# A change to a kernel

A Trainium2 kernel in raw Bass. Each change is traced through the code before it is run; then its result is given, and at the end why.

## The inputs

From the reference program:

~~~python
kernel_name = 'mk_xattn_seq_d1_seqx_r8_1af5b7'
_drawn_inputs = setup_inputs
def setup_inputs(seed: int=0):
    np.random.seed(seed)
    _w = jnp.asarray
    def _rec_inputs():
        import jax
        import jax.numpy as jnp
        _rk = jax.random.key(seed)
        x = -0.0002928 + 1 * jax.random.normal(jax.random.fold_in(_rk, 1), (16, 100, 128), jnp.float32)
        _lenS = 100 - jax.random.randint(jax.random.fold_in(_rk, 7), (16,), 0, max(1, 100 // 4) + 1, jnp.int32)
        _lenS2 = 1444 - jax.random.randint(jax.random.fold_in(_rk, 8), (16,), 0, max(1, 1444 // 4) + 1, jnp.int32)
        _ctx_1024P = jax.random.normal(jax.random.fold_in(_rk, 11), (16, 16, 128), jnp.float32)
        _ctx_1024c = jax.random.dirichlet(jax.random.fold_in(_rk, 511), 0.3 * jnp.ones((16,), jnp.float32), (16, 1444))
        _ctx_1024t = jnp.einsum('bsk,bkd->bsd', _ctx_1024c, _ctx_1024P)
        _ctx_1024t = _ctx_1024t * jax.lax.rsqrt(jnp.mean(jnp.square(_ctx_1024t)) + 1e-12) * 0.953939
        ctx_1024 = -1.39393e-06 + 0.999914 * (_ctx_1024t + 0.3 * jax.random.normal(jax.random.fold_in(_rk, 611), (16, 1444, 128), jnp.float32))
        return (x, ctx_1024)
    x, ctx_1024 = _rec_inputs()
    def _L0_xattn_setup():
        import jax, jax.numpy as jnp
        import numpy as np
        NUM_HEADS = 16
        NEG = jnp.float32(-2 ** 32 + 1)
        key = jax.random.key(seed)
        ks = jax.random.split(key, 6)
        B, S, D = (2, 256, 128)
        init = (2.0 / (D + D)) ** 0.5
        return {'queries': jax.random.normal(ks[0], (B, S, D), jnp.float32), 'keys': jax.random.normal(ks[1], (B, S, D), jnp.float32), 'values': jax.random.normal(ks[2], (B, S, D), jnp.float32), 'Wq': jax.random.normal(ks[3], (D, D), jnp.float32) * init, 'bq': jnp.zeros((D,), jnp.float32), 'Wk': jax.random.normal(ks[4], (D, D), jnp.float32) * init, 'bk': jnp.zeros((D,), jnp.float32), 'Wv': jax.random.normal(ks[5], (D, D), jnp.float32) * init, 'bv': jnp.zeros((D,), jnp.float32)}
    _L0_xattn_all = _L0_xattn_setup()
    _L0_xattn_in = {k: v for k, v in _L0_xattn_all.items() if k in ('Wq', 'bq', 'Wk', 'bk', 'Wv', 'bv')}
    del _L0_xattn_all
    return {'x': x, 'ctx_1024': ctx_1024, 'L0_xattn_Wq': _L0_xattn_in['Wq'], 'L0_xattn_bq': _L0_xattn_in['bq'], 'L0_xattn_Wk': _L0_xattn_in['Wk'], 'L0_xattn_bk': _L0_xattn_in['bk'], 'L0_xattn_Wv': _L0_xattn_in['Wv'], 'L0_xattn_bv': _L0_xattn_in['bv']}
def setup_inputs(seed=0):
    import zlib
    import numpy as np
    out = dict(_drawn_inputs(seed))
    spreads = {'L0_xattn_bq': (0.0, 0.8), 'L0_xattn_bk': (0.0, 2.0), 'L0_xattn_bv': (0.0, 0.1)}
    factors = {}
    for name, (base, spread) in spreads.items():
        noise = np.random.default_rng([zlib.crc32(name.encode()), seed]).standard_normal(out[name].shape)
        drawn = base * np.exp(spread * noise) if base else spread * noise
        out[name] = jnp.asarray(drawn.astype(out[name].dtype))
    for name, factor in factors.items():
        out[name] = (out[name] * factor).astype(out[name].dtype)
    return out
~~~

## The kernel

This version passes the check below. Parts that the changes do not touch are left out, as marked.

~~~python
from contextlib import ExitStack
import concourse.bass as bass
from concourse import mybir
F32 = mybir.dt.float32
F32R = mybir.dt.float32r
I32 = mybir.dt.int32
ALU = mybir.AluOpType
ACT = mybir.ActivationFunctionType
AX = mybir.AxisListType
P = 128
BANK = 512
SLOTS = 4
HEADS = 16
QUAD = 4
PAIR = 2
VCOLS = 32
TILE = 64
SCORE_SLOTS = 3
PROB_SLOTS = 6
LEAD = 3
BOUND_LIMIT = 60.0
DEN_FLOOR = 1e-30
WARM_UPS = 9
NEG = float(2 ** 32)
# ... lines 25 to 36 left out
):
    B, SQ, D = x.shape
    SK = ctxT.shape[2]
    DH = D // HEADS
    SCALE = 1.0 / DH ** 0.5
    KT = -(-SK // P)
    SKP = KT * P
    QUADS = HEADS // QUAD
    PAIRS = HEADS // PAIR
    HALVES = 2
    HALF_PAIRS = PAIRS // HALVES
    HALF_QUADS = QUADS // HALVES
    UNITS = KT * HALVES
    TILES = P // TILE
    TILE_HEADS = QUAD // TILES
    TCOLS = TILE_HEADS * SQ
    QCOLS = QUAD * SQ
    PCOLS = PAIR * SQ
    VW = D + 1
    VGROUP = 3
    VGROUPS = KT // VGROUP
    KCHUNKS = SKP // BANK
    QB = 4
    QGROUPS = B // QB
    assert D == P and DH * QUAD == 32 and VGROUP * VW <= BANK and HALF_PAIRS * VCOLS == P
    assert UNITS % SCORE_SLOTS == 0 and UNITS % PROB_SLOTS == 0 and B % 2 == 0 and B % QB == 0
    assert LEAD == SCORE_SLOTS and UNITS % LEAD == 0
    assert QB * SQ <= BANK and 2 * QB * SQ <= SK and QGROUPS <= QUADS and QCOLS <= BANK and HALVES * PCOLS <= BANK
    EARLY_UNITS = VGROUPS // HALF_QUADS
    CYCLE = LEAD
    CYCLES = UNITS // CYCLE
    Q_BANKS = (0, 5, 6, 7)
    K_BANKS = (1, 2, 3)
    V_BANKS = (0, 1, 2, 3)
    Q_SPREAD_BANK = 4
    K_SPREAD_BANKS = (4, 5, 6, 7)
    assert SLOTS * DH == 32 and TILES in (1, HALF_QUADS) and HALF_QUADS * QCOLS == HALF_PAIRS * PCOLS
    REPLICAS = SLOTS * QUADS
    Q_HIGH, Q_LOW, K_HIGH, K_LOW = range(4)
    ctx = ExitStack()
    with ctx:
        def sb(name, shape, dt=F32):
            return ctx.enter_context(nc.sbuf_tensor(name, shape, dt))
        def sem(name):
            return ctx.enter_context(nc.semaphore(name))
# ... lines 82 to 89 left out
        ident = sb("ident", [P, P])
# ... lines 91 to 105 left out
        keep = sb("keep", [P, KT])
        values = sb("values", [P, 2, KT, PAIRS, VCOLS])
        probs = sb("probs", [P, PROB_SLOTS, HALF_QUADS, QCOLS])
        o_sb = sb("o_sb", [P, HALVES * PCOLS])
        inv_den = sb("inv_den", [SQ, HALVES * PAIR, HALF_PAIRS])
        o_norm = sb("o_norm", [SQ, D])
        x_sb = sb("x_sb", [SQ, B, D])
        q_sum = sb("q_sum", [SQ, B])
        q_mask = sb("q_mask", [SQ, B])
# ... lines 115 to 124 left out
        g_mask = probs[:].rearrange("p a b c -> p (a b c)")[:, 0:SKP]
        g_scores = probs[:].rearrange("p a b c -> p (a b c)")[0:SQ, SKP:2 * SKP]
        g_probsT = values[:, 1].rearrange("p a b c -> p (a b c)")[:, 0:KT * P].rearrange("p (n q) -> p n q", q=P)
        g_query = o_sb[:, 0:SQ]
        g_out = o_norm
        g_stat = sb("g_stat", [SQ, 4])
        xT_sb = values[:, 1].rearrange("p a b c -> p (a b c)")[:, 0:B * SQ]
        q_high = k_parts[:, 1, 0:QGROUPS, 0:QB * SQ]
        q_low = k_parts[:, 1, 0:QGROUPS, QB * SQ:2 * QB * SQ]
        psum = ctx.enter_context(nc.psum_tensor("psum", [P, SCORE_SLOTS * HALF_QUADS + 2, BANK], F32))
        scores_ps = psum[:, 0:SCORE_SLOTS * HALF_QUADS, :].rearrange("p (a b) c -> p a b c", b=HALF_QUADS)
        o_ps = psum[:, SCORE_SLOTS * HALF_QUADS, :]
        work_ps = psum[:, SCORE_SLOTS * HALF_QUADS + 1, :]
        first_xT_loaded = sem("first_xT_loaded")
        xT_loaded = sem("xT_loaded")
        wq_loaded = sem("wq_loaded")
        bq_loaded = sem("bq_loaded")
# ... lines 142 to 147 left out
        pads_zeroed = sem("pads_zeroed")
# ... lines 149 to 161 left out
        first_k_selected = sem("first_k_selected")
        first_k_spread = sem("first_k_spread")
        q_replicated = sem("q_replicated")
        q_masked = sem("q_masked")
        first_projected = sem("first_projected")
        first_evacuated = sem("first_evacuated")
        work_filled = sem("work_filled")
        work_free = sem("work_free")
# ... lines 170 to 181 left out
        o_copied = sem("o_copied")
        den_read = sem("den_read")
        den_inverted = sem("den_inverted")
        o_half_normed = sem("o_half_normed")
        out_ready = sem("out_ready")
        out_stored = sem("out_stored")
        bound_made = sem("bound_made")
# ... lines 189 to 192 left out
        path_chosen = sem("path_chosen")
        g_loaded = sem("g_loaded")
# ... lines 195 to 207 left out
        g_out_made = sem("g_out_made")
        g_stored = sem("g_stored")
        FIRST_WORKS = KCHUNKS + VGROUPS + KCHUNKS
        WORKS = VGROUPS + 1 + KCHUNKS
        def works_before(b):
            if isinstance(b, int) and b == 0:
                return 0
            skipped = KCHUNKS if isinstance(b, int) and b == B - 1 else 0
            return FIRST_WORKS + WORKS * (b - 1) - skipped
        def pairs_loop(eng, first, last, body):
            with nc.Fori(0, (last - first) // 2, engines=[eng.engine], hint_back_edge=True) as i:
                for k in range(2):
                    body(first + k + 2 * i, (first + k) % 2)
        def general_path(eng, body, after=lambda: None):
            eng.wait_ge(path_chosen, 1)
            passed = eng.value_load(bounded[0:1, 0:1], min_val=0, max_val=B)
            with eng.If(passed < B):
                with nc.Fori(0, B, engines=[eng.engine]) as b:
                    body(b)
                after()
        def row(ap, b):
            return ap[b] if isinstance(b, int) else ap[bass.ds(b, 1)].rearrange("a p n -> (a p) n")
        def x_rows(b):
            return x_sb[:, b, :] if isinstance(b, int) else x_sb[:, bass.ds(b, 1), :].rearrange("q a d -> q (a d)")
        block = ctx.enter_context(nc.Block())
        @block.sync
        def _(sp):
            def load_keys(b, parity):
                sp.dma_start(keyT[:, parity, 0:SK], row(ctxT, b)).then_inc(key_loaded[parity], 16)
            def replicate(parity, source, slots):
                for t in range(QUADS):
                    for s in slots:
                        sp.dma_start(k_parts[s:P:SLOTS, parity, t, 0:SK].bitcast(F32),
                                     source[t:P:QUADS, :].bitcast(F32)).then_inc(k_replicated, 16)
            def spread_keys(b, parity):
                sp.wait_ge(k_high_ready, b + 1)
                replicate(parity, k_high, (0, 2))
                sp.wait_ge(k_low_ready, b + 1)
                replicate(parity, k_low, (1, 3))
            def store(b):
                sp.wait_ge(out_ready, b + 1)
                sp.dma_start(row(out, b), x_rows(b)).then_inc(out_stored, 16)
            sp.dma_start(wk_sb[:], Wk).then_inc(wk_loaded, 16)
            for c in range(KCHUNKS):
                end = min((c + 1) * BANK, SK)
# ... lines 253 to 258 left out
            for ready, count, source, slots in ((q_relued, 2 * QGROUPS, q_high, (0, 1)), (q_split, 3, q_low, (2, 3))):
                sp.wait_ge(ready, count)
                for t in range(QUADS):
                    for n in slots:
                        sp.dma_start(
                            query_rep[n:P:SLOTS, t, :].rearrange("p (g n) -> p g n", n=QB * SQ).bitcast(F32),
                            source[t:P:QUADS].bitcast(F32)).then_inc(q_replicated, 16)
            sp.wait_ge(first_evacuated, KCHUNKS + VGROUPS)
            load_keys(2, 0)
            sp.wait_ge(first_q_selected, 1)
            sp.wait_ge(q_replicated, 16 * REPLICAS)
            spread_keys(1, 1)
            sp.wait_ge(work_filled, KCHUNKS + VGROUPS)
            load_keys(3, 1)
            sp.wait_ge(scores_ready, UNITS)
            spread_keys(2, 0)
            def batch(b, parity, load=True, spread=True):
                if load:
                    sp.wait_ge(work_filled, works_before(b) + VGROUPS)
                    load_keys(b + 3, 1 - parity)
                if spread:
                    sp.wait_ge(scores_ready, UNITS * (b + 1))
                    spread_keys(b + 2, parity)
                store(b - 1)
            pairs_loop(sp, 1, B - 3, batch)
            batch(B - 3, (B - 3) % 2, load=False)
            store(B - 3)
            store(B - 2)
            store(B - 1)
            sp.wait_ge(out_stored, 16 * B)
            def general(b):
                sp.dma_start(x_rows(b), row(x, b)).then_inc(g_loaded, 16)
                sp.dma_start(keyT[:, 0, 0:SK], row(ctxT, b)).then_inc(g_loaded, 16)
                sp.wait_ge(g_out_made, b + 1)
                sp.dma_start(row(out, b), g_out[:]).then_inc(g_stored, 16)
            general_path(sp, general, lambda: sp.wait_ge(g_stored, 16 * B))
        @block.gpsimd
        def _(pool):
            selected = selectors[:].bitcast(F32)
            nc.gpsimd.memset(selected, 0.0).then_inc(selecting, 1)
            pool.wait_ge(selecting, 1)
            for kind, copies in ((Q_HIGH, slice(0, 2)), (Q_LOW, slice(2, 4)),
# ... lines 301 to 319 left out
            pool.wait_ge(ident_ready, 2)
            nc.gpsimd.memset(values[:, 0, :, :, PAIR * DH + 1:], 0.0).then_inc(values_zeroed, 1)
            nc.gpsimd.memset(k_parts[:, :, :, SK:SKP].bitcast(F32), 0.0).then_inc(pads_zeroed, 1)
            pool.wait_ge(q_projected, QGROUPS)
            nc.gpsimd.memset(values[:, 1, :, :, PAIR * DH + 1:], 0.0).then_inc(values_zeroed, 1)
        @block.scalar
        def _(act):
# ... lines 327 to 358 left out
            def batch(b, parity):
                for u in range(UNITS):
                    act.wait_ge(scores_ready, UNITS * b + u + 1)
                    if not isinstance(b, int) or b > 0 or u >= PROB_SLOTS:
                        act.wait_ge(pv_done, UNITS * b + u + 1 - PROB_SLOTS)
                    nc.scalar.activation(probs[:, u % PROB_SLOTS], scores_ps[:, u % SCORE_SLOTS, :, 0:QCOLS],
                                         ACT.Exp, scale=SCALE).then_inc(probs_ready, 1)
# ... lines 366 to 368 left out
            def general(b):
                with nc.Fori(0, HEADS, engines=[act.engine]) as h:
                    n = b * HEADS + h
                    act.wait_ge(g_masked, 4 * n + 4)
                    nc.scalar.activation(g_scores[:, 0:SK], g_scores[:, 0:SK], ACT.Exp, bias=g_stat[:, 1:2],
                                         accum_out=g_stat[:, 2:3]).then_inc(g_exped, 1)
            general_path(act, general)
        @block.tensor
        def _(pe):
            def work(index):
                if not isinstance(index, int) or index > 0:
                    pe.wait_ge(work_free, index)
# ... lines 381 to 389 left out
                    mm = nc.tensor.matmul(bank[m:m + VCOLS, n * VW:(n + 1) * VW],
                                          keyT[:, parity, at + m:at + m + VCOLS], wv_sb[:], start=True, stop=True)
                return mm
            def transpose_outputs():
                for n in range(HALVES * PAIR):
                    mm = nc.tensor.transpose(work_ps[0:SQ, n * P:(n + 1) * P], o_sb[:, n * SQ:(n + 1) * SQ],
                                             ident[:])
                return mm
            def prepare(b, parity, k, index):
                if k == 0:
                    pe.wait_ge(key_loaded[parity], 8 * (b - parity) + 16 * parity)
                work(index)
                if k < KCHUNKS:
                    mm = project_keys(work_ps, parity, k)
                else:
                    for n in range(VGROUP):
                        mm = project_values(work_ps, parity, k - KCHUNKS, n)
                mm.then_inc(work_filled, 1)
# ... lines 408 to 428 left out
            def value_products(b, parity, u):
                kt, half = divmod(u, HALVES)
                if u == 0:
                    pe.wait_ge(v_ready, (KT + 1) * (b + 1))
                    if not isinstance(b, int) or b > 0:
                        pe.wait_ge(o_copied, b)
                pe.wait_ge(probs_ready, UNITS * b + u + 1)
                for c in range(HALF_PAIRS):
                    n, tile = divmod(c, TILES)
                    mm = nc.tensor.matmul(
                        o_ps[c * VCOLS:(c + 1) * VCOLS, half * PCOLS:(half + 1) * PCOLS],
                        values[:, parity, kt, half * HALF_PAIRS + c, :],
                        probs[:, u % PROB_SLOTS, tile, n * PCOLS:(n + 1) * PCOLS],
                        start=(u == 0), stop=(kt == KT - 1), skip_group_check=True)
                mm.then_inc(pv_done, 1)
            NEXT, AFTER = 1, 2
            OUTPUTS = (-1, 0)
            KEYS = tuple((c, AFTER) for c in range(KCHUNKS))
            VALUES = tuple((KCHUNKS + g, NEXT) for g in range(VGROUPS))
            SIDE_WORK = tuple((step,) for step in VALUES + KEYS + (OUTPUTS,))
            FIRST_SIDE_WORK = (((0, NEXT), (1, NEXT)), ((2, NEXT),), *((step,) for step in VALUES), KEYS[0:2], KEYS[2:])
            LAST_SIDE_WORK = ((), (OUTPUTS,)) + ((),) * (CYCLES - 2)
            assert CYCLES == len(SIDE_WORK) == len(FIRST_SIDE_WORK) == len(LAST_SIDE_WORK)
            def batch(b, parity, first=False, last=False, keys=True):
                used = works_before(b)
                side = FIRST_SIDE_WORK if first else LAST_SIDE_WORK if last else SIDE_WORK
                def next_scores(u):
                    if u < UNITS:
                        scores(b, parity, u)
                    elif not last:
                        scores(b + 1, 1 - parity, u - UNITS)
                def side_work(step):
                    nonlocal used
                    k, ahead = step
                    if step == OUTPUTS:
                        work(used)
                        pe.wait_ge(o_copied, b)
                        transpose_outputs().then_inc(work_filled, 1)
                        used = used + 1
                    elif keys or ahead == NEXT:
                        prepare(b + ahead, (parity + ahead) % 2, k, used)
                        used = used + 1
                for cycle in range(CYCLES):
                    units = range(cycle * CYCLE, (cycle + 1) * CYCLE)
                    for step in side[cycle][:-1]:
                        side_work(step)
                    for u in units:
                        next_scores(u + LEAD)
                    for step in side[cycle][-1:]:
                        side_work(step)
                    if last and cycle == CYCLES // 2:
                        check_batches(used)
                    if last and cycle == CYCLES // 2 + 1:
                        count_batches()
                    for u in units:
                        value_products(b, parity, u)
                return used
# ... lines 486 to 558 left out
            batch(B - 3, (B - 3) % 2)
            batch(B - 2, (B - 2) % 2, keys=False)
            used = batch(B - 1, 1, last=True)
            pe.wait_ge(path_chosen, 1)
            pe.wait_ge(o_copied, B)
            transpose_outputs().then_inc(work_filled, 1)
            def general(b):
                pe.wait_ge(g_loaded, 32 * (b + 1))
                for c in range(KCHUNKS):
                    nc.tensor.matmul(psum[:, c, :], wk_mixed[:], keyT[:, 0, c * BANK:(c + 1) * BANK],
                                     start=True, stop=True)
                    nc.tensor.matmul(psum[:, KCHUNKS + c, :], ones[:], keyT[:, 0, c * BANK:(c + 1) * BANK],
                                     start=True, stop=True).then_inc(g_projected, 1)
                pe.wait_ge(g_keys_made, 3 * (b + 1))
                for kt in range(KT):
                    c, n = divmod(kt, BANK // P)
                    nc.tensor.matmul(psum[:, c, n * P:(n + 1) * P], keyT[:, 0, kt * P:(kt + 1) * P],
                                     wv_sb[:, 0:D], start=True, stop=True).then_inc(g_values_projected, 1)
                with nc.Fori(0, HEADS, engines=[pe.engine]) as h:
                    n = b * HEADS + h
                    pe.wait_ge(g_prepared, 2 * (b + 1))
                    pe.wait_ge(g_query_made, n + 1)
                    for c in range(KCHUNKS):
                        mm = nc.tensor.matmul(psum[0:SQ, c, :], g_query, g_keys[:, c * BANK:(c + 1) * BANK],
                                              start=True, stop=True)
                    mm.then_inc(g_scored, 1)
                    pe.wait_ge(g_exped, n + 1)
                    for kt in range(KT):
                        c, m = divmod(kt, BANK // P)
                        mm = nc.tensor.transpose(psum[:, KCHUNKS + c, m * P:m * P + SQ],
                                                 g_scores[:, kt * P:(kt + 1) * P], ident[0:SQ, 0:SQ])
                    mm.then_inc(g_transposed, 1)
                    pe.wait_ge(g_copied, n + 1)
                    for kt in range(KT):
                        mm = nc.tensor.matmul(work_ps[0:SQ, 0:DH], g_probsT[:, kt, 0:SQ],
                                              g_values[:, kt, bass.ds(h * DH, DH)],
                                              start=(kt == 0), stop=(kt == KT - 1))
                    mm.then_inc(g_summed, 1)
            general_path(pe, general)
        @block.vector
        def _(dve):
            v = nc.vector
            def read_keys(b, c, index, before=True):
                end = min((c + 1) * BANK, SK)
                filled, free, bank = (work_filled, work_free, work_ps) if before else \
                    (first_projected, first_evacuated, psum[:, K_BANKS[c], :])
                if c == 0 and before:
                    dve.wait_ge(k_high_ready, b)
                    dve.wait_ge(k_cent_ready, b)
                dve.wait_ge(filled, index + 1)
                v.tensor_scalar(k_raw[:, c * BANK:end], bank[:, 0:end - c * BANK], bk_sb[:], None,
                                ALU.add, ALU.max, accum_out=k_chunk_max[:, c:c + 1]).then_inc(free, 1)
# ... lines 611 to 623 left out
            def bound_scores(b, parity):
                at = slice(b, b + 1) if isinstance(b, int) else bass.ds(b, 1)
                v.tensor_tensor(bound_terms[:, at], k_max[:, parity:parity + 1], q_max[:, at], ALU.mult
                                ).then_inc(bound_made, 1)
            def finish_values(b, parity, g, index, before=True):
                rows = slice(g * VGROUP, (g + 1) * VGROUP)
                filled, free, bank = (work_filled, work_free, work_ps) if before else \
                    (first_projected, first_evacuated, psum[:, V_BANKS[g], :])
                dve.wait_ge(filled, index + 1)
                work = bank[:, 0:VGROUP * VW].rearrange("p (n w) -> p n w", w=VW)
                v.tensor_scalar(keep[:, rows], work[:, :, D], 0.0, None, ALU.not_equal).then_inc(keep_ready, 1)
                v.tensor_tensor(v_biased[:, g % 2], work[:, :, 0:D],
                                bv_sb[:].unsqueeze(1).to_broadcast([P, VGROUP, D]), ALU.add
                                ).then_inc(free, 1)
                dve.wait_ge(keep_ready, VGROUPS * b + g + 1)
                dve.wait_ge(free, index + 1)
                for n in range(VGROUP):
                    kt = g * VGROUP + n
                    v.tensor_scalar(values[:, parity, kt, :, 0:PAIR * DH],
                                    v_biased[:, g % 2, n].rearrange("p (a w) -> p a w", w=PAIR * DH),
                                    0.0, keep[:, kt:kt + 1], ALU.max, ALU.mult).then_inc(v_ready, 1)
            def finish_keep(b, parity):
                v.tensor_copy(values[:, parity, :, :, PAIR * DH],
                              keep[:].unsqueeze(2).to_broadcast([P, KT, PAIRS])).then_inc(v_ready, 1)
                at = slice(b, b + 1) if isinstance(b, int) else bass.ds(b, 1)
                v.tensor_reduce(kept_keys[:, at], keep[:], AX.X, ALU.add).then_inc(kept_counted, 1)
            def spread_queries(b, parity):
                src = query_rep[:, :, b * SQ:(b + 1) * SQ] if isinstance(b, int) else \
                    query_rep[:, :, bass.ds(b * SQ, SQ)]
                for t in range(QUADS):
                    ins = v.tensor_tensor(
                        query_bd[:, parity, t, :].rearrange("p (h q) -> p h q", h=TILE_HEADS),
                        src[:, t].bitcast(F32).unsqueeze(1).to_broadcast([P, TILE_HEADS, SQ]),
                        blockmask[:].unsqueeze(2).to_broadcast([P, TILE_HEADS, SQ]), ALU.mult)
                ins.then_inc(qbd_ready, 1)
            def copy_outputs(b):
                dve.wait_ge(pv_done, UNITS * (b + 1))
                v.tensor_copy(o_sb[:], o_ps[:, 0:HALVES * PCOLS]).then_inc(o_copied, 1)
            def finish_outputs(b, index):
                dve.wait_ge(work_filled, index + 1)
                t = work_ps[0:SQ, :].rearrange("q (rj c w) -> q rj c w", c=HALF_PAIRS, w=VCOLS)
                v.tensor_scalar(inv_den[:], t[:, :, :, PAIR * DH], DEN_FLOOR, None, ALU.max).then_inc(den_read, 1)
                dve.wait_ge(den_read, b + 1)
                v.reciprocal(inv_den[:], inv_den[:]).then_inc(den_inverted, 1)
                dve.wait_ge(den_inverted, b + 1)
                o = o_norm[:].rearrange("q (r c j d) -> q r c j d", r=HALVES, c=HALF_PAIRS, j=PAIR)
                t = work_ps[0:SQ, :].rearrange("q (r j c w) -> q r j c w", r=HALVES, j=PAIR, w=VCOLS)
                i = inv_den[:].rearrange("q (r j) c -> q r j c", j=PAIR)
                for j, done in ((0, o_half_normed), (1, work_free)):
                    v.tensor_tensor(o[:, :, :, j, :], t[:, :, j, :, j * DH:(j + 1) * DH],
                                    i[:, :, j, :].unsqueeze(3).to_broadcast([SQ, HALVES, HALF_PAIRS, DH]),
                                    ALU.mult).then_inc(done, 1)
                dve.wait_ge(o_half_normed, b + 1)
                dve.wait_ge(work_free, index + 1)
                at = slice(b, b + 1) if isinstance(b, int) else bass.ds(b, 1)
                v.scalar_tensor_tensor(out=x_rows(b), in0=o_norm[:], scalar=q_mask[:, at], in1=x_rows(b),
                                       op0=ALU.mult, op1=ALU.add).then_inc(out_ready, 1)
            def split_keys(b, parity, used):
                max_keys(b, parity, used)
                if isinstance(b, int) and b == 1:
                    dve.wait_ge(first_k_selected, KCHUNKS * QUADS)
                else:
                    dve.wait_ge(k_replicated, 16 * REPLICAS * (b - 1))
                center_keys(k_high, parity, k_high_ready)
                center_keys(k_cent, parity, k_cent_ready)
            def finish_keys(b):
                dve.wait_ge(k_high_ready, b + 1)
                dve.wait_ge(k_cent_ready, b + 1)
                low_keys(k_low_ready)
            def first_batch():
# ... lines 694 to 700 left out
                dve.wait_ge(mask_step, 1 + QUAD)
                dve.wait_ge(q_replicated, 16 * REPLICAS)
                spread_queries(1, 1)
                for g in range(1, VGROUPS):
                    finish_values(1, 1, g, used + g)
                finish_keep(1, 1)
                max_queries()
                bound_scores(0, 0)
                bound_scores(1, 1)
                mask_queries()
                used = used + VGROUPS
                for c in range(KCHUNKS):
                    read_keys(2, c, used + c)
                split_keys(2, 0, used + KCHUNKS)
            def batch(b, parity, last=False, keys=True):
                used = works_before(b)
                copy_outputs(b - 1)
                if last:
                    finish_outputs(b - 1, used)
                    return used + 1
                finish_keys(b + 1)
                for g in range(VGROUPS):
                    finish_values(b + 1, 1 - parity, g, used + g)
                    if g == 0:
                        spread_queries(b + 1, 1 - parity)
                finish_keep(b + 1, 1 - parity)
                bound_scores(b + 1, 1 - parity)
                used = used + VGROUPS
                if keys:
                    for c in range(KCHUNKS):
                        read_keys(b + 2, c, used + c)
                    used = used + KCHUNKS
                    split_keys(b + 2, parity, used)
                finish_outputs(b - 1, used)
            def mask_queries():
                dve.wait_ge(x_loaded, 16)
                v.tensor_reduce(q_sum[:], x_sb[:], AX.X, ALU.add).then_inc(q_masked, 1)
                dve.wait_ge(q_masked, 2)
                v.tensor_scalar(q_mask[:], q_sum[:], 0.0, None, ALU.not_equal).then_inc(q_masked, 1)
                dve.wait_ge(q_masked, 3)
            def max_queries():
                v.tensor_reduce(q_max[:], queryT[:].rearrange("p (b q) -> p b q", b=B), AX.X, ALU.max
                                ).then_inc(q_masked, 1)
                dve.wait_ge(q_masked, 1)
            def low_queries(groups, at):
                relued = queryT[:].rearrange("p (g n) -> p g n", n=QB * SQ)
                v.tensor_tensor(q_low[:, groups, at], relued[:, groups, at], q_high[:, groups, at].bitcast(F32),
                                ALU.subtract).then_inc(q_split, 1)
            def mix_columns(target, source, done):
                v.tensor_copy(target[:].rearrange("d (i t) -> d i t", t=QUADS),
                              source[:].rearrange("d (t i) -> d i t", t=QUADS)).then_inc(done, 1)
# ... lines 752 to 781 left out
            pairs_loop(dve, 1, B - 3, batch)
            batch(B - 3, (B - 3) % 2)
            batch(B - 2, (B - 2) % 2, keys=False)
            used = batch(B - 1, 1, last=True)
            dve.wait_ge(checks_summed, 1)
            v.tensor_reduce(batch_checks[:, 0:1], work_ps[0:B, 0:HEADS], AX.X, ALU.max).then_inc(check_step, 1)
            v.tensor_scalar(batch_checks[:, 2:3], work_ps[0:B, HEADS:HEADS + 1], 0.5, None, ALU.is_ge
                            ).then_inc(check_step, 1)
# ... lines 790 to 794 left out
                            ).then_inc(check_step, 1)
            dve.wait_ge(checks_summed, 2)
            v.tensor_copy(bounded[:], work_ps[0:1, 0:1]).then_inc(path_chosen, 1)
            copy_outputs(B - 1)
            finish_outputs(B - 1, used)
            def flat(ap, parts=P):
                return ap.rearrange("p (c n) -> p c n", n=BANK)
            def general(b):
                at = bass.ds(b, 1)
                dve.wait_ge(g_projected, KCHUNKS * (b + 1))
                v.tensor_scalar(flat(g_keys[:]), psum[:, 0:KCHUNKS, :], bk_sb[:], 0.0, ALU.add, ALU.max
                                ).then_inc(g_keys_made, 1)
                v.tensor_scalar(flat(g_keep[:]), psum[:, KCHUNKS:2 * KCHUNKS, :], 0.0, None, ALU.not_equal
                                ).then_inc(g_keys_made, 1)
                dve.wait_ge(g_keys_made, 3 * b + 2)
                v.tensor_scalar(g_mask, g_keep[:], -1.0, NEG, ALU.add, ALU.mult).then_inc(g_keys_made, 1)
                dve.wait_ge(g_values_projected, KT * (b + 1))
                for c in range(KCHUNKS):
                    n = BANK // P
                    ins = v.tensor_tensor(g_values[:, c * n:(c + 1) * n, :],
                                          psum[:, c, :].rearrange("p (n w) -> p n w", w=D),
                                          bv_sb[:].unsqueeze(1).to_broadcast([P, n, D]), ALU.add)
                ins.then_inc(g_prepared, 1)
                dve.wait_ge(g_prepared, 2 * b + 1)
                v.tensor_scalar(g_values, g_values, 0.0, None, ALU.max).then_inc(g_prepared, 1)
                with nc.Fori(0, HEADS, engines=[dve.engine]) as h:
                    n = b * HEADS + h
                    dve.wait_ge(g_keys_made, 3 * (b + 1))
                    v.tensor_scalar(g_query, queryT[:, bass.ds(b * SQ, SQ)], head_sum[:, bass.ds(h, 1)], None,
                                    ALU.mult).then_inc(g_query_made, 1)
                    dve.wait_ge(g_scored, n + 1)
                    v.scalar_tensor_tensor(out=flat(g_scores, SQ), in0=psum[0:SQ, 0:KCHUNKS, :], scalar=SCALE,
                                           in1=flat(g_keep[0:SQ, :]), op0=ALU.mult, op1=ALU.mult
                                           ).then_inc(g_masked, 1)
                    dve.wait_ge(g_masked, 4 * n + 1)
                    v.tensor_tensor(g_scores, g_scores, g_mask[0:SQ], ALU.add).then_inc(g_masked, 1)
                    dve.wait_ge(g_masked, 4 * n + 2)
                    v.tensor_reduce(g_stat[:, 0:1], g_scores[:, 0:SK], AX.X, ALU.max).then_inc(g_masked, 1)
                    dve.wait_ge(g_masked, 4 * n + 3)
                    v.memset(g_scores[:, SK:SKP], 0.0)
                    v.tensor_scalar(g_stat[:, 1:2], g_stat[:, 0:1], -1.0, None, ALU.mult).then_inc(g_masked, 1)
                    dve.wait_ge(g_exped, n + 1)
                    v.reciprocal(g_stat[:, 3:4], g_stat[:, 2:3]).then_inc(g_inverted, 1)
                    dve.wait_ge(g_transposed, n + 1)
                    for c in range(KCHUNKS):
                        m = BANK // P
                        ins = v.tensor_copy(g_probsT[:, c * m:(c + 1) * m, 0:SQ],
                                            psum[:, KCHUNKS + c, :].rearrange("p (n q) -> p n q", q=P)[:, :, 0:SQ])
                    ins.then_inc(g_copied, 1)
                    dve.wait_ge(g_summed, n + 1)
                    dve.wait_ge(g_inverted, n + 1)
                    v.tensor_scalar(g_out[:, bass.ds(h * DH, DH)], work_ps[0:SQ, 0:DH], g_stat[:, 3:4], None,
                                    ALU.mult).then_inc(g_head_done, 1)
                dve.wait_ge(g_head_done, HEADS * (b + 1))
                v.scalar_tensor_tensor(out=g_out[:], in0=g_out[:], scalar=q_mask[:, at],
                                       in1=x_rows(b),
                                       op0=ALU.mult, op1=ALU.add).then_inc(g_out_made, 1)
                dve.wait_ge(g_stored, 16 * (b + 1))
            general_path(dve, general)
def kernel(**inputs):
# ... lines 855 to 870 left out
    args = [nc.dram_tensor(f"in_{name}", value.shape, mybir.dt.from_np(value.dtype), kind="ExternalInput").ap()
            for name, value in arrays.items()]
    args.append(nc.dram_tensor("out", a["x"].shape, F32, kind="ExternalOutput").ap())
# ... lines 874 to 877 left out
~~~

## The check

Each version is built for the chip and then run in the instruction-level simulator with its race detector on. The run must end, and the outputs must be finite and agree with the reference within bounds. A version can fail by a data race, a semaphore race, a deadlock, NaN or inf, wrong values, a read of memory that it has not written, or a refusal by the build. The simulator fills memory that was never written with NaN and refuses most reads of bytes that still belong to an earlier tile.

## Change 1, to the kernel above

~~~diff
--- before.py
+++ after.py
@@ -62,6 +62,9 @@
     assert UNITS % SCORE_SLOTS == 0 and UNITS % PROB_SLOTS == 0 and B % 2 == 0 and B % QB == 0
     assert LEAD == SCORE_SLOTS and UNITS % LEAD == 0
     assert QB * SQ <= BANK and 2 * QB * SQ <= SK and QGROUPS <= QUADS and QCOLS <= BANK and HALVES * PCOLS <= BANK
+    SPANS = 4
+    SPAN = SQ // SPANS
+    assert SPANS * SPAN == SQ and SPAN <= 32 and HALVES * PAIR * SPANS * 32 == BANK and VCOLS == 32
     EARLY_UNITS = VGROUPS // HALF_QUADS
     CYCLE = LEAD
     CYCLES = UNITS // CYCLE
@@ -106,9 +109,11 @@
         keep = sb("keep", [P, KT])
         values = sb("values", [P, 2, KT, PAIRS, VCOLS])
         probs = sb("probs", [P, PROB_SLOTS, HALF_QUADS, QCOLS])
-        o_sb = sb("o_sb", [P, HALVES * PCOLS])
-        inv_den = sb("inv_den", [SQ, HALVES * PAIR, HALF_PAIRS])
-        o_norm = sb("o_norm", [SQ, D])
+        turned = sb("turned", [P, HALVES, PAIR, SPANS, VCOLS])
+        inv_den = sb("inv_den", [P, HALVES, PAIR, SPANS])
+        o_norm = sb("o_norm", [P, HALVES, SPANS, PAIR * DH])
+        residual = sb("residual", [P, 2, HALVES, SPANS, PAIR * DH])
+        row_mask = sb("row_mask", [P, SPANS, B])
         x_sb = sb("x_sb", [SQ, B, D])
         q_sum = sb("q_sum", [SQ, B])
         q_mask = sb("q_mask", [SQ, B])
@@ -125,8 +130,8 @@
         g_mask = probs[:].rearrange("p a b c -> p (a b c)")[:, 0:SKP]
         g_scores = probs[:].rearrange("p a b c -> p (a b c)")[0:SQ, SKP:2 * SKP]
         g_probsT = values[:, 1].rearrange("p a b c -> p (a b c)")[:, 0:KT * P].rearrange("p (n q) -> p n q", q=P)
-        g_query = o_sb[:, 0:SQ]
-        g_out = o_norm
+        g_query = turned[:].rearrange("p h j g w -> p (h j g w)")[:, 0:SQ]
+        g_out = o_norm[0:SQ].rearrange("q h g e -> q (h g e)")
         g_stat = sb("g_stat", [SQ, 4])
         xT_sb = values[:, 1].rearrange("p a b c -> p (a b c)")[:, 0:B * SQ]
         q_high = k_parts[:, 1, 0:QGROUPS, 0:QB * SQ]
@@ -135,6 +140,7 @@
         scores_ps = psum[:, 0:SCORE_SLOTS * HALF_QUADS, :].rearrange("p (a b) c -> p a b c", b=HALF_QUADS)
         o_ps = psum[:, SCORE_SLOTS * HALF_QUADS, :]
         work_ps = psum[:, SCORE_SLOTS * HALF_QUADS + 1, :]
+        o_spans = o_ps.rearrange("p (h j g r) -> p h j g r", h=HALVES, j=PAIR, g=SPANS)
         first_xT_loaded = sem("first_xT_loaded")
         xT_loaded = sem("xT_loaded")
         wq_loaded = sem("wq_loaded")
@@ -162,7 +168,11 @@
         first_k_selected = sem("first_k_selected")
         first_k_spread = sem("first_k_spread")
         q_replicated = sem("q_replicated")
+        q_summed = sem("q_summed")
         q_masked = sem("q_masked")
+        q_maxed = sem("q_maxed")
+        rows_masked = sem("rows_masked")
+        residual_loaded = [sem("even_residual_loaded"), sem("odd_residual_loaded")]
         first_projected = sem("first_projected")
         first_evacuated = sem("first_evacuated")
         work_filled = sem("work_filled")
@@ -182,6 +192,7 @@
         o_copied = sem("o_copied")
         den_read = sem("den_read")
         den_inverted = sem("den_inverted")
+        den_masked = sem("den_masked")
         o_half_normed = sem("o_half_normed")
         out_ready = sem("out_ready")
         out_stored = sem("out_stored")
@@ -208,7 +219,7 @@
         g_out_made = sem("g_out_made")
         g_stored = sem("g_stored")
         FIRST_WORKS = KCHUNKS + VGROUPS + KCHUNKS
-        WORKS = VGROUPS + 1 + KCHUNKS
+        WORKS = VGROUPS + KCHUNKS
         def works_before(b):
             if isinstance(b, int) and b == 0:
                 return 0
@@ -244,9 +255,26 @@
                 replicate(parity, k_high, (0, 2))
                 sp.wait_ge(k_low_ready, b + 1)
                 replicate(parity, k_low, (1, 3))
-            def store(b):
+            def by_spans(ap, b, c):
+                return row(ap, b).rearrange("(g r) (h c e) -> c r h g e", r=SPAN, h=HALVES, e=PAIR * DH)[c]
+            def load_residual(b, parity):
+                for c in range(HALF_PAIRS):
+                    at = c * VCOLS
+                    sp.dma_start(residual[at:at + SPAN, parity], by_spans(x, b, c)
+                                 ).then_inc(residual_loaded[parity], 16)
+            def store(b, parity):
                 sp.wait_ge(out_ready, b + 1)
-                sp.dma_start(row(out, b), x_rows(b)).then_inc(out_stored, 16)
+                for c in range(HALF_PAIRS):
+                    at = c * VCOLS
+                    sp.dma_start(by_spans(out, b, c), residual[at:at + SPAN, parity]).then_inc(out_stored, 16)
+            def spread_masks():
+                sp.wait_ge(q_masked, 1)
+                sp.wait_ge(pads_zeroed, 4)
+                for c in range(HALF_PAIRS):
+                    for g in range(SPANS):
+                        at = c * VCOLS
+                        sp.dma_start(row_mask[at:at + SPAN, g, :], q_mask[g * SPAN:(g + 1) * SPAN, :]
+                                     ).then_inc(rows_masked, 16)
             sp.dma_start(wk_sb[:], Wk).then_inc(wk_loaded, 16)
             for c in range(KCHUNKS):
                 end = min((c + 1) * BANK, SK)
@@ -268,29 +296,33 @@
             sp.wait_ge(first_q_selected, 1)
             sp.wait_ge(q_replicated, 16 * REPLICAS)
             spread_keys(1, 1)
+            spread_masks()
+            load_residual(0, 0)
+            load_residual(1, 1)
             sp.wait_ge(work_filled, KCHUNKS + VGROUPS)
             load_keys(3, 1)
             sp.wait_ge(scores_ready, UNITS)
             spread_keys(2, 0)
             def batch(b, parity, load=True, spread=True):
+                store(b - 1, 1 - parity)
                 if load:
                     sp.wait_ge(work_filled, works_before(b) + VGROUPS)
                     load_keys(b + 3, 1 - parity)
+                sp.wait_ge(out_stored, 16 * HALF_PAIRS * b)
+                load_residual(b + 1, 1 - parity)
                 if spread:
                     sp.wait_ge(scores_ready, UNITS * (b + 1))
                     spread_keys(b + 2, parity)
-                store(b - 1)
             pairs_loop(sp, 1, B - 3, batch)
             batch(B - 3, (B - 3) % 2, load=False)
-            store(B - 3)
-            store(B - 2)
-            store(B - 1)
-            sp.wait_ge(out_stored, 16 * B)
+            batch(B - 2, (B - 2) % 2, load=False, spread=False)
+            store(B - 2, B % 2)
+            store(B - 1, 1 - B % 2)
+            sp.wait_ge(out_stored, 16 * HALF_PAIRS * B)
             def general(b):
-                sp.dma_start(x_rows(b), row(x, b)).then_inc(g_loaded, 16)
                 sp.dma_start(keyT[:, 0, 0:SK], row(ctxT, b)).then_inc(g_loaded, 16)
                 sp.wait_ge(g_out_made, b + 1)
-                sp.dma_start(row(out, b), g_out[:]).then_inc(g_stored, 16)
+                sp.dma_start(row(out, b), g_out).then_inc(g_stored, 16)
             general_path(sp, general, lambda: sp.wait_ge(g_stored, 16 * B))
         @block.gpsimd
         def _(pool):
@@ -320,6 +352,8 @@
             pool.wait_ge(ident_ready, 2)
             nc.gpsimd.memset(values[:, 0, :, :, PAIR * DH + 1:], 0.0).then_inc(values_zeroed, 1)
             nc.gpsimd.memset(k_parts[:, :, :, SK:SKP].bitcast(F32), 0.0).then_inc(pads_zeroed, 1)
+            nc.gpsimd.memset(residual[:], 0.0)
+            nc.gpsimd.memset(row_mask[:], 0.0).then_inc(pads_zeroed, 1)
             pool.wait_ge(q_projected, QGROUPS)
             nc.gpsimd.memset(values[:, 1, :, :, PAIR * DH + 1:], 0.0).then_inc(values_zeroed, 1)
         @block.scalar
@@ -390,11 +424,6 @@
                     mm = nc.tensor.matmul(bank[m:m + VCOLS, n * VW:(n + 1) * VW],
                                           keyT[:, parity, at + m:at + m + VCOLS], wv_sb[:], start=True, stop=True)
                 return mm
-            def transpose_outputs():
-                for n in range(HALVES * PAIR):
-                    mm = nc.tensor.transpose(work_ps[0:SQ, n * P:(n + 1) * P], o_sb[:, n * SQ:(n + 1) * SQ],
-                                             ident[:])
-                return mm
             def prepare(b, parity, k, index):
                 if k == 0:
                     pe.wait_ge(key_loaded[parity], 8 * (b - parity) + 16 * parity)
@@ -436,18 +465,18 @@
                 for c in range(HALF_PAIRS):
                     n, tile = divmod(c, TILES)
                     mm = nc.tensor.matmul(
-                        o_ps[c * VCOLS:(c + 1) * VCOLS, half * PCOLS:(half + 1) * PCOLS],
+                        o_spans[c * VCOLS:(c + 1) * VCOLS, half, :, :, 0:SPAN],
                         values[:, parity, kt, half * HALF_PAIRS + c, :],
-                        probs[:, u % PROB_SLOTS, tile, n * PCOLS:(n + 1) * PCOLS],
+                        probs[:, u % PROB_SLOTS, tile, n * PCOLS:(n + 1) * PCOLS].rearrange(
+                            "p (j g r) -> p j g r", j=PAIR, r=SPAN),
                         start=(u == 0), stop=(kt == KT - 1), skip_group_check=True)
                 mm.then_inc(pv_done, 1)
             NEXT, AFTER = 1, 2
-            OUTPUTS = (-1, 0)
             KEYS = tuple((c, AFTER) for c in range(KCHUNKS))
             VALUES = tuple((KCHUNKS + g, NEXT) for g in range(VGROUPS))
-            SIDE_WORK = tuple((step,) for step in VALUES + KEYS + (OUTPUTS,))
+            SIDE_WORK = tuple((step,) for step in VALUES + KEYS) + ((),)
             FIRST_SIDE_WORK = (((0, NEXT), (1, NEXT)), ((2, NEXT),), *((step,) for step in VALUES), KEYS[0:2], KEYS[2:])
-            LAST_SIDE_WORK = ((), (OUTPUTS,)) + ((),) * (CYCLES - 2)
+            LAST_SIDE_WORK = ((),) * CYCLES
             assert CYCLES == len(SIDE_WORK) == len(FIRST_SIDE_WORK) == len(LAST_SIDE_WORK)
             def batch(b, parity, first=False, last=False, keys=True):
                 used = works_before(b)
@@ -460,12 +489,7 @@
                 def side_work(step):
                     nonlocal used
                     k, ahead = step
-                    if step == OUTPUTS:
-                        work(used)
-                        pe.wait_ge(o_copied, b)
-                        transpose_outputs().then_inc(work_filled, 1)
-                        used = used + 1
-                    elif keys or ahead == NEXT:
+                    if keys or ahead == NEXT:
                         prepare(b + ahead, (parity + ahead) % 2, k, used)
                         used = used + 1
                 for cycle in range(CYCLES):
@@ -559,11 +583,8 @@
             batch(B - 3, (B - 3) % 2)
             batch(B - 2, (B - 2) % 2, keys=False)
             used = batch(B - 1, 1, last=True)
-            pe.wait_ge(path_chosen, 1)
-            pe.wait_ge(o_copied, B)
-            transpose_outputs().then_inc(work_filled, 1)
             def general(b):
-                pe.wait_ge(g_loaded, 32 * (b + 1))
+                pe.wait_ge(g_loaded, 16 * (b + 1))
                 for c in range(KCHUNKS):
                     nc.tensor.matmul(psum[:, c, :], wk_mixed[:], keyT[:, 0, c * BANK:(c + 1) * BANK],
                                      start=True, stop=True)
@@ -656,28 +677,27 @@
                         src[:, t].bitcast(F32).unsqueeze(1).to_broadcast([P, TILE_HEADS, SQ]),
                         blockmask[:].unsqueeze(2).to_broadcast([P, TILE_HEADS, SQ]), ALU.mult)
                 ins.then_inc(qbd_ready, 1)
-            def copy_outputs(b):
+            def turn_outputs(b):
                 dve.wait_ge(pv_done, UNITS * (b + 1))
-                v.tensor_copy(o_sb[:], o_ps[:, 0:HALVES * PCOLS]).then_inc(o_copied, 1)
-            def finish_outputs(b, index):
-                dve.wait_ge(work_filled, index + 1)
-                t = work_ps[0:SQ, :].rearrange("q (rj c w) -> q rj c w", c=HALF_PAIRS, w=VCOLS)
-                v.tensor_scalar(inv_den[:], t[:, :, :, PAIR * DH], DEN_FLOOR, None, ALU.max).then_inc(den_read, 1)
+                v.transpose(turned[:].rearrange("p h j g w -> p (h j g w)"), o_ps).then_inc(o_copied, 1)
+            def finish_outputs(b, parity):
+                at = slice(b, b + 1) if isinstance(b, int) else bass.ds(b, 1)
+                dve.wait_ge(o_copied, b + 1)
+                v.tensor_scalar(inv_den[:], turned[:, :, :, :, PAIR * DH], DEN_FLOOR, None, ALU.max).then_inc(den_read, 1)
                 dve.wait_ge(den_read, b + 1)
                 v.reciprocal(inv_den[:], inv_den[:]).then_inc(den_inverted, 1)
                 dve.wait_ge(den_inverted, b + 1)
-                o = o_norm[:].rearrange("q (r c j d) -> q r c j d", r=HALVES, c=HALF_PAIRS, j=PAIR)
-                t = work_ps[0:SQ, :].rearrange("q (r j c w) -> q r j c w", r=HALVES, j=PAIR, w=VCOLS)
-                i = inv_den[:].rearrange("q (r j) c -> q r j c", j=PAIR)
-                for j, done in ((0, o_half_normed), (1, work_free)):
-                    v.tensor_tensor(o[:, :, :, j, :], t[:, :, j, :, j * DH:(j + 1) * DH],
-                                    i[:, :, j, :].unsqueeze(3).to_broadcast([SQ, HALVES, HALF_PAIRS, DH]),
-                                    ALU.mult).then_inc(done, 1)
-                dve.wait_ge(o_half_normed, b + 1)
-                dve.wait_ge(work_free, index + 1)
-                at = slice(b, b + 1) if isinstance(b, int) else bass.ds(b, 1)
-                v.scalar_tensor_tensor(out=x_rows(b), in0=o_norm[:], scalar=q_mask[:, at], in1=x_rows(b),
-                                       op0=ALU.mult, op1=ALU.add).then_inc(out_ready, 1)
+                i = inv_den[:].rearrange("p h j g -> p (h j) g")
+                v.tensor_tensor(i, i, row_mask[:, :, at].rearrange("p g a -> p (g a)").unsqueeze(1).to_broadcast(
+                    [P, HALVES * PAIR, SPANS]), ALU.mult).then_inc(den_masked, 1)
+                dve.wait_ge(den_masked, b + 1)
+                for j in range(PAIR):
+                    v.tensor_tensor(o_norm[:, :, :, j * DH:(j + 1) * DH], turned[:, :, j, :, j * DH:(j + 1) * DH],
+                                    inv_den[:, :, j].unsqueeze(3).to_broadcast([P, HALVES, SPANS, DH]),
+                                    ALU.mult).then_inc(o_half_normed, 1)
+                dve.wait_ge(o_half_normed, PAIR * (b + 1))
+                dve.wait_ge(residual_loaded[parity], 8 * HALF_PAIRS * (b - parity) + 16 * HALF_PAIRS)
+                v.tensor_tensor(residual[:, parity], residual[:, parity], o_norm[:], ALU.add).then_inc(out_ready, 1)
             def split_keys(b, parity, used):
                 max_keys(b, parity, used)
                 if isinstance(b, int) and b == 1:
@@ -701,23 +721,24 @@
                 dve.wait_ge(mask_step, 1 + QUAD)
                 dve.wait_ge(q_replicated, 16 * REPLICAS)
                 spread_queries(1, 1)
+                mask_queries()
                 for g in range(1, VGROUPS):
                     finish_values(1, 1, g, used + g)
                 finish_keep(1, 1)
                 max_queries()
                 bound_scores(0, 0)
                 bound_scores(1, 1)
-                mask_queries()
                 used = used + VGROUPS
                 for c in range(KCHUNKS):
                     read_keys(2, c, used + c)
                 split_keys(2, 0, used + KCHUNKS)
+                dve.wait_ge(rows_masked, 16 * HALF_PAIRS * SPANS)
             def batch(b, parity, last=False, keys=True):
                 used = works_before(b)
-                copy_outputs(b - 1)
+                turn_outputs(b - 1)
+                finish_outputs(b - 1, 1 - parity)
                 if last:
-                    finish_outputs(b - 1, used)
-                    return used + 1
+                    return
                 finish_keys(b + 1)
                 for g in range(VGROUPS):
                     finish_values(b + 1, 1 - parity, g, used + g)
@@ -729,19 +750,16 @@
                 if keys:
                     for c in range(KCHUNKS):
                         read_keys(b + 2, c, used + c)
-                    used = used + KCHUNKS
-                    split_keys(b + 2, parity, used)
-                finish_outputs(b - 1, used)
+                    split_keys(b + 2, parity, used + KCHUNKS)
             def mask_queries():
                 dve.wait_ge(x_loaded, 16)
-                v.tensor_reduce(q_sum[:], x_sb[:], AX.X, ALU.add).then_inc(q_masked, 1)
-                dve.wait_ge(q_masked, 2)
+                v.tensor_reduce(q_sum[:], x_sb[:], AX.X, ALU.add).then_inc(q_summed, 1)
+                dve.wait_ge(q_summed, 1)
                 v.tensor_scalar(q_mask[:], q_sum[:], 0.0, None, ALU.not_equal).then_inc(q_masked, 1)
-                dve.wait_ge(q_masked, 3)
             def max_queries():
                 v.tensor_reduce(q_max[:], queryT[:].rearrange("p (b q) -> p b q", b=B), AX.X, ALU.max
-                                ).then_inc(q_masked, 1)
-                dve.wait_ge(q_masked, 1)
+                                ).then_inc(q_maxed, 1)
+                dve.wait_ge(q_maxed, 1)
             def low_queries(groups, at):
                 relued = queryT[:].rearrange("p (g n) -> p g n", n=QB * SQ)
                 v.tensor_tensor(q_low[:, groups, at], relued[:, groups, at], q_high[:, groups, at].bitcast(F32),
@@ -782,7 +800,7 @@
             pairs_loop(dve, 1, B - 3, batch)
             batch(B - 3, (B - 3) % 2)
             batch(B - 2, (B - 2) % 2, keys=False)
-            used = batch(B - 1, 1, last=True)
+            batch(B - 1, 1, last=True)
             dve.wait_ge(checks_summed, 1)
             v.tensor_reduce(batch_checks[:, 0:1], work_ps[0:B, 0:HEADS], AX.X, ALU.max).then_inc(check_step, 1)
             v.tensor_scalar(batch_checks[:, 2:3], work_ps[0:B, HEADS:HEADS + 1], 0.5, None, ALU.is_ge
@@ -795,8 +813,8 @@
                             ).then_inc(check_step, 1)
             dve.wait_ge(checks_summed, 2)
             v.tensor_copy(bounded[:], work_ps[0:1, 0:1]).then_inc(path_chosen, 1)
-            copy_outputs(B - 1)
-            finish_outputs(B - 1, used)
+            turn_outputs(B - 1)
+            finish_outputs(B - 1, 1)
             def flat(ap, parts=P):
                 return ap.rearrange("p (c n) -> p c n", n=BANK)
             def general(b):
@@ -846,7 +864,7 @@
                     v.tensor_scalar(g_out[:, bass.ds(h * DH, DH)], work_ps[0:SQ, 0:DH], g_stat[:, 3:4], None,
                                     ALU.mult).then_inc(g_head_done, 1)
                 dve.wait_ge(g_head_done, HEADS * (b + 1))
-                v.scalar_tensor_tensor(out=g_out[:], in0=g_out[:], scalar=q_mask[:, at],
+                v.scalar_tensor_tensor(out=g_out, in0=g_out, scalar=q_mask[:, at],
                                        in1=x_rows(b),
                                        op0=ALU.mult, op1=ALU.add).then_inc(g_out_made, 1)
                 dve.wait_ge(g_stored, 16 * (b + 1))
~~~

### Trace

1. The diff, hunk by hunk.
- Constants: SPANS=4, SPAN=25, with asserts.
- Buffers: `o_sb` becomes `turned` [128,2,2,4,32]. `inv_den` and `o_norm` are now partition-wide. `residual` and `row_mask` are new.
- Aliases: `g_query` and `g_out`. View: `o_spans` on PSUM bank 6.
- Semaphores: `q_summed`, `q_maxed`, `rows_masked`, two `residual_loaded`, `den_masked`.
- `WORKS` goes from 8 to 7.
- SP: `by_spans`, `load_residual`, `store`, `spread_masks`, a reordered batch, and general without the x load.
- Pool: two memsets, one increment of `pads_zeroed`.
- PE: no output transposes, a strided PV output, new side-work tables.
- DVE: `turn_outputs`, a new `finish_outputs`, `mask_queries` moved earlier.

2. Shapes. SQ=100, DH=8, PCOLS=200, HALF_PAIRS=4, KT=12, UNITS=24, CYCLES=8. The asserts hold: 4*25=100, 25<=32 and 2*2*4*32=512. The matmul output `o_spans[c*VCOLS:(c+1)*VCOLS, half, :, :, 0:SPAN]` is [32,2,4,25]. The moving operand, `probs` split as "p (j g r)", is [128,2,4,25]. Both have 200 columns, three free dims, one bank. Query g*25+r of head j lands in column ((h*2+j)*4+g)*32+r.

3. Accumulation bits. `start=(u == 0)` is set for four matmuls, one per quadrant, all half 0. The Trainium skill's PSUM page says such a matmul clears the bits of the whole bank in its quadrant and leaves the data. At u=1 the half-1 columns therefore have clear bits and are overwritten; u=2 on adds. Spreading the columns changes none of this, because both halves remain in bank 6.

4. The transpose: `v.transpose(turned..., o_ps)` takes [128,512] fp32 PSUM to SBUF. The skill's VectorE page gives 32x32 independent blocks, so turned[32c+r, h, j, g, w] = o_ps[32c+w, block hjg, r]. Here w is the value channel: 0-15 the pair, 16 the denominator, 17 on zeros. Only one operand is in PSUM, and the write goes to SBUF.

5. Does it read unwritten PSUM? PV never writes columns 25..31 of each span, and columns 400-511 of bank 6 were outside the old read. Bank 6 is in `Q_BANKS` (400 columns per group of queries) and in `K_SPREAD_BANKS`, where keys go in chunks of BANK, of which the first two are 512 wide. `project_queries` and `select` are left out, so full coverage is not shown; the bank lists make it likely. Clearing bits does not erase data.

6. If that data is finite, what happens to it? It reaches rows r=25..31 only. There `inv_den` is max(garbage,1e-30) inverted, at most 1e30, then multiplied by `row_mask`, which Pool zeroes and the DMAs fill only in rows at..at+25. The product is 0, then 0 times garbage is 0, then `residual` row 0 plus 0. Nothing infinite arises, and those rows are never stored.

7. DVE operands. `inv_den[:]` and `turned[:, :, :, :, 16]` are both [128,2,2,4]. `row_mask[:, :, at]` is [128,4,1], merged to [128,4] and broadcast over 4, against `i` [128,4,4]. The merge has outer stride 16 beside a size-1 dim; the address pattern is legal, though the builder's treatment of the merge is not visible. The numerator slices are [128,2,4,8], the final add [128,2,4,16].

8. DVE read-after-write. The skill warns that a same-engine read needs a semaphore. turned: `wait_ge(o_copied, b + 1)`. inv_den: den_read, den_inverted and den_masked, each at b+1. o_norm: `wait_ge(o_half_normed, PAIR * (b + 1))`, with two increments per batch. residual: residual_loaded. Reuse of `turned` in the next batch follows that o_half_normed wait, so its readers have finished.

9. Output mapping. `by_spans` gives "(g r) (h c e) -> c r h g e", [25,2,4,16] for each c. Column h*64+c*16+e equals the former "(r c j d)" order with e=j*8+d. The SBUF side `residual[at:at+SPAN, parity]` has the same shape, with partitions in dim 0.

10. Work counting. FIRST_WORKS=10: three NEXT key steps, four values, three AFTER keys. A middle batch has 4+3=7, and `SIDE_WORK` has 7 steps plus `()`, eight cycles. Batch 14 without keys uses 4: works_before(14)=101, plus 4 gives 105, and works_before(15)=10+98-3=105. DVE increments work_free once per group or chunk, also 105 by then. `check_batches(used)` is left out; the used it receives is 105, which is reached. SP's `works_before(b) + VGROUPS` still marks the end of batch b's value steps.

11. Removed transposes. PE loses waits on path_chosen and `o_copied, B`, but `general_path` itself waits path_chosen. PE's `wait_ge(o_copied, b)` at u=0 still holds bank 6 until DVE's transpose of b-1 completes. No bank collision follows: scores use banks 0-5, work uses 7.

12. SP order: can store-first deadlock? In batch b, SP waits out_ready>=b. DVE gives it at the start of its batch b after pv_done 24*b, so PE must finish batch b-1. PE then needs the spread keys of b and loaded keys of b+1, both from SP batch b-2. DVE needs residual b-1, loaded in SP batch b-2 (or the prologue). `k_low_ready` b+3 comes from DVE batch b+1 after turn_outputs(b), which needs PE batch b, served by SP batch b-1. No cycle closes.

13. Residual trips. Prologue: batches 0 and 1. b=1: store 0, wait out_stored 64, load 2 into parity 0. b=7: store 6, wait 448, load 8. b=14: store 13, wait 896, load 15. Each wait equals everything issued so far, so no partial mixture can meet it. DVE waits 64 for batches 0 and 1, 128 for 2 and 3, 512 for 14 and 15; the next load of that parity follows the store, hence out_ready. Final: 16*4*16=1024.

14. Masks. SP waits `q_masked` 1, now raised only by the q_mask write, and `pads_zeroed` 4. Two of its increments are printed; the other two would be in omitted Pool lines. The residual memset has no increment, but each Q7 core runs instructions in order, so completion of the following row_mask memset on all cores implies it. `mask_queries` sits after DVE's q_replicated wait, which SP satisfies earlier, so SP and DVE do not block each other. DVE waits rows_masked 16*4*4=256, all sixteen DMAs, before any `finish_outputs`.

15. A hidden waiter for q_masked 3 would hang; the printed ones were only in `mask_queries`. The general path no longer reloads x_sb, which is right since nothing overwrites it now, and g_loaded drops to 16 per batch on both sides. `turned` offers 512 columns for g_query's 100.

16. SBUF growth is 448+1024+256=1728 bytes per partition, small.

17. Weighing. Every printed order, count and mapping closes. The riskiest access is the full-bank transpose reading pad columns; it is closed for values by the zero rows of `row_mask`, and for initialization by the probable earlier key spread into bank 6. The pads_zeroed count and the size-1 merge remain unseen. The forecast is that the version should pass.

Verdict before the run: it passes the check (chance of passing: 77 in 100).

### Result

The version passed the check.

## Why change 1 passed

A near version failed with a data race:

~~~text
RaceCondition: Single-core race (core 0)
READ(row_mask) without proper synchronization with prior op WRITE(row_mask) that updates rows_masked to 16, but this READ only waited on rows_masked >= 0. The prior op is SDMA packets on HWDGE queue of SP (qSPDynamicHW) engines 0,1,2,3,4 (#41 on engine 0).
Prior Instruction I-102 :  SP DMACopy wait:S[pads_zeroed]>=4 out=[dt.float32@row_mask_set:[[64, 25], [1, 16]]] in=[dt.float32@q_mask_set:[[16, 25], [1, 16]]] queue=qSPDynamicHW mode=Copy oob_is_err=True cce_op=AluOpType.bypass single_packet=False ant_dge_precooked=False  update:S[rows_masked]+=16
[cut]
~~~

From that version to this one:

~~~diff
--- before.py
+++ after.py
@@ -173,5 +173,5 @@
         q_maxed = sem("q_maxed")
         rows_masked = sem("rows_masked")
-        residual_loaded = sem("residual_loaded")
+        residual_loaded = [sem("even_residual_loaded"), sem("odd_residual_loaded")]
         first_projected = sem("first_projected")
         first_evacuated = sem("first_evacuated")
@@ -261,5 +261,6 @@
                 for c in range(HALF_PAIRS):
                     at = c * VCOLS
-                    sp.dma_start(residual[at:at + SPAN, parity], by_spans(x, b, c)).then_inc(residual_loaded, 16)
+                    sp.dma_start(residual[at:at + SPAN, parity], by_spans(x, b, c)
+                                 ).then_inc(residual_loaded[parity], 16)
             def store(b, parity):
                 sp.wait_ge(out_ready, b + 1)
@@ -686,6 +687,4 @@
                 dve.wait_ge(den_read, b + 1)
                 v.reciprocal(inv_den[:], inv_den[:]).then_inc(den_inverted, 1)
-                if isinstance(b, int) and b == 0:
-                    dve.wait_ge(rows_masked, 16 * HALF_PAIRS * SPANS)
                 dve.wait_ge(den_inverted, b + 1)
                 i = inv_den[:].rearrange("p h j g -> p (h j) g")
@@ -698,5 +697,5 @@
                                     ALU.mult).then_inc(o_half_normed, 1)
                 dve.wait_ge(o_half_normed, PAIR * (b + 1))
-                dve.wait_ge(residual_loaded, 16 * HALF_PAIRS * (b + 1))
+                dve.wait_ge(residual_loaded[parity], 8 * HALF_PAIRS * (b - parity) + 16 * HALF_PAIRS)
                 v.tensor_tensor(residual[:, parity], residual[:, parity], o_norm[:], ALU.add).then_inc(out_ready, 1)
             def split_keys(b, parity, used):
@@ -734,4 +733,5 @@
                     read_keys(2, c, used + c)
                 split_keys(2, 0, used + KCHUNKS)
+                dve.wait_ge(rows_masked, 16 * HALF_PAIRS * SPANS)
             def batch(b, parity, last=False, keys=True):
                 used = works_before(b)
~~~

The reads of `row_mask` are where the near version broke. Sixteen SP DMAs fill it, and DVE reads it in every `finish_outputs`. The rule, from the code and the message: the reader must be ordered after all sixteen DMAs, here by a wait for the whole `rows_masked` count, 16*4*4 = 256. Here `dve.wait_ge(rows_masked, 16 * HALF_PAIRS * SPANS)` closes `first_batch`, so DVE passes it before any `finish_outputs`.

The near version held the same wait inside `finish_outputs`, under `if isinstance(b, int) and b == 0`. Batch 0 is finished from `pairs_loop(dve, 1, B - 3, batch)`, whose `b` is `first + k + 2 * i` with a loop register. `b - 1` is therefore no Python int and the wait was never emitted. The later calls with an int have b of 12 to 15. The message agrees: the read "only waited on rows_masked >= 0".

The near version also counted all residual loads on one `residual_loaded`, with the loads of batches 0 and 1 in flight together. The DMA page warns that increments of the later DMAs can then meet the earlier wait. That was likely a second fault; the part of the message shown does not name it, and it was not run alone. The two semaphores by parity remove it.

On a chip. No chip run of this version is shown, and a pass in the simulator leaves that open.

The trace in hindsight. Step 14 decided it: "DVE waits rows_masked 16*4*4=256, all sixteen DMAs, before any `finish_outputs`". Step 13 closed the residual counts, which recount to 64, 128 and 512. Step 5 rested on left-out lines for earlier writes to bank 6; the pass settles the pad reads for the simulator. It likewise settles the two unseen `pads_zeroed` increments, the size-1 merge of step 7 and step 15's hidden waiter. Steps 10 and 14 also leaned on left-out code (`check_batches`, the omitted Pool lines, the call of `first_batch` ahead of `pairs_loop`).

To carry over. When a one-time wait is guarded by `isinstance(b, int) and b == 0`, check whether that batch is reached from a device loop, where `b` is an expression and the wait disappears. Where loads for two buffers are in flight together and a wait counts only one of them, check that each has its own semaphore.
